# A change to a kernel

A Trainium2 kernel in raw Bass. Each change is traced through the code before it is run; then its result is given, and at the end why.

## The inputs

From the reference program:

~~~python
kernel_name = 'mk_xattn_ffn_d2_seqx_r8_2c94a7'
~~~

The reference program's inputs, by name, type and shape:

~~~text
x: float32 [32, 128, 128]
ctx_1024: float32 [32, 128, 128]
L0_xattn_Wq: float32 [128, 128]
L0_xattn_bq: float32 [128]
L0_xattn_Wk: float32 [128, 128]
L0_xattn_bk: float32 [128]
L0_xattn_Wv: float32 [128, 128]
L0_xattn_bv: float32 [128]
L0_xattn_Wo: float32 [128, 128]
L0_xattn_bo: float32 [128]
L0_ffn_clip_x: float32 [1]
L0_ffn_clip_down: float32 [1]
L0_ffn_w_gate: float32 [352, 128]
L0_ffn_w_up: float32 [352, 128]
L0_ffn_w_down: float32 [128, 352]
L1_xattn_Wq: float32 [128, 128]
L1_xattn_Wk: float32 [128, 128]
L1_xattn_Wv: float32 [128, 128]
L1_xattn_bv: float32 [128]
L1_xattn_Wo: float32 [128, 128]
L1_xattn_bo: float32 [128]
L1_ffn_gate_w: float32 [16, 128]
L1_ffn_expert_bias: float32 [16]
L1_ffn_w1: float32 [16, 128, 128]
L1_ffn_w2: float32 [16, 128, 128]
L1_ffn_w3: float32 [16, 128, 128]
L1_ffn_sw1: float32 [128, 128]
L1_ffn_sw2: float32 [128, 128]
L1_ffn_sw3: float32 [128, 128]
~~~

## The kernel

This version passes the check below. Parts that the changes do not touch are left out, as marked.

~~~python
from contextlib import ExitStack, contextmanager
import concourse.bass as bass
from concourse import mybir
F32 = mybir.dt.float32
F16 = mybir.dt.float16
BF16 = mybir.dt.bfloat16
ALU = mybir.AluOpType
ACT = mybir.ActivationFunctionType
AX = mybir.AxisListType
ABSMAX = bass.bass_isa.ReduceOp.absmax
P = 128
B = 32
S = 128
D = 128
H = 16
DK = D // H
HG = 4
NG = H // HG
CB = 4
CT = CB * S
NC = B // CB
NT = B * S
# ... lines 23 to 41 left out
def span(n, size):
    return slice(n * size, (n + 1) * size) if isinstance(n, int) else bass.ds(n * size, size)
def pipeline(eng, stages, peel=2):
    deepest = max(lag for lag, _ in stages)
    assert deepest <= peel and peel % 2 == 0
    for n in range(peel):
        for lag, stage in stages:
            if n >= lag:
                stage(n - lag, (n - lag) % 2)
    with every(eng, peel, NC, 2) as c:
        for u in range(2):
            for lag, stage in stages:
                stage(c + (u - lag) if u != lag else c, (u - lag) % 2)
    for n in range(NC, NC + deepest):
        for lag, stage in stages:
            if n - lag < NC:
                stage(n - lag, (n - lag) % 2)
def build(nc, x, ctxT, w, consts, outT):
    ds = bass.ds
    with ExitStack() as top:
# ... lines 62 to 65 left out
        X = sb("X", [P, B, D])
        XNT = sb("XNT", [P, NT])
        STATS = sb("STATS", [P, B, 6])
        MEAN = sb("MEAN", [P, B])
        RSTD = sb("RSTD", [P, B])
        tmpB = sb("tmpB", [P, 4, B])
# ... lines 72 to 87 left out
        QD = [half[:, n * 8192:(n + 1) * 8192].rearrange("p (g h t) -> p g h t", g=NG, h=HG) for n in (0, 1)]
        KD = [half[:, n * 8192:(n + 1) * 8192].rearrange("p (g h t) -> p g h t", g=NG, h=HG) for n in (2, 3)]
        QP = [half[:, 32768 + n * 2048:32768 + (n + 1) * 2048].rearrange("p (g t) -> p g t", g=NG) for n in (0, 1)]
        KP = [half[:, 36864 + n * 2048:36864 + (n + 1) * 2048].rearrange("p (g t) -> p g t", g=NG) for n in (0, 1)]
        bank = [top.enter_context(nc.psum_tensor(f"bank{n}", [P, 512], F32)) for n in range(8)]
# ... lines 93 to 127 left out
        def ln_transpose(tag, XN):
            normed, turned, kept = sem(f"normed_{tag}"), sem(f"turned_{tag}"), sem(f"xnt_kept_{tag}")
            FREE = 2
            with nc.Block() as block:
                @block.vector
                def _(dve):
                    with every(dve, 0, NC, 2) as c:
                        for u in range(2):
# ... lines 136 to 140 left out
                            ins.then_inc(normed, 1)
                @block.tensor
                def _(pe):
                    pe.sem_inc(turned, FREE)
                    with every(pe, 0, NC, 2) as c:
                        for u in range(2):
                            pe.wait_ge(normed, c + u + 1)
# ... lines 148 to 158 left out
        def projections(L, qk, vs):
            t = f"L{L}"
            with ExitStack() as own:
# ... lines 162 to 165 left out
                normed, turned, kept = sem(f"x_normed_{t}"), sem(f"x_turned_{t}"), sem(f"xnt_kept_{t}")
# ... lines 167 to 173 left out
                with nc.Block() as block:
                    @block.gpsimd
                    def _(pool):
                        def add_bias(n, u):
                            pool.wait_ge(normed, n + 1)
# ... lines 179 to 189 left out
                    def _(sp):
                        def load(n, u):
                            sp.wait_ge(v_mm, n + 1)
                            sp.dma_start(CX[:, u, :], ctxT[:, span(n, CT)]).then_inc(cx_in[u], 16)
                        def store(n, u):
                            sp.wait_ge(lo, n * 2 + (2 + 2 * FREE))
                            for part in range(4):
                                sp.dma_start(qk[part, :, span(n, CT)], HL[:, u, part, :]).then_inc(stored[u], 16)
                            sp.wait_ge(vc, n + (1 + FREE))
                            sp.dma_start(vs[:, span(n, CB * H * VW)], VS[:, u, :, :]).then_inc(stored[u], 16)
                        pipeline(sp, [(0, load), (2, store)])
                        for u in range(2):
                            sp.wait_ge(stored[u], 16 * NSTORE * (NC // 2 + 1))
                    @block.tensor
                    def _(pe):
                        def turn(n, u):
                            pe.wait_ge(normed, n + 1)
# ... lines 207 to 213 left out
                            pe.wait_ge(cx_in[u], (n - u) * 8 + 16)
                            nc.tensor.matmul(bank[4 * u + 1][:, :], WK[:, L, :], CX[:, u, :],
                                             start=True, stop=True).then_inc(k_mm, 1)
                            pe.wait_ge(vc, n + 1)
                            for j in range(CB):
                                ins = nc.tensor.matmul(bank[4 * u + 2][:, j * D:(j + 1) * D],
                                                       CX[:, u, j * S:(j + 1) * S], WV[:, L, :],
                                                       start=True, stop=True)
                            ins.then_inc(v_mm, 1)
                            pe.wait_ge(kept, n + (1 + FREE))
                            nc.tensor.matmul(bank[4 * u][:, :], WQ[:, L, :], XNT[:, span(n, CT)],
                                             start=True, stop=True).then_inc(q_mm, 1)
                        pe.sem_inc(v_mm, FREE)
                        pe.sem_inc(turned, FREE)
                        pipeline(pe, [(1, turn), (2, project)])
                    @block.scalar
                    def _(act):
                        def keep(n, u):
                            act.wait_ge(turned, n + (1 + FREE))
                            nc.scalar.copy(XNT[:, span(n, CT)], bank[4 * u + 3][:, :]).then_inc(kept, 1)
                        def halves(n, u):
                            act.wait_ge(stored[u], (n - u) * (16 * NSTORE // 2) + 16 * NSTORE)
                            act.wait_ge(k_mm, n + 1)
                            nc.scalar.activation(HL[:, u, 2, :], bank[4 * u + 1][:, :], ACT.Identity,
                                                 bias=bqk[:, L, 1:2]).then_inc(hi, 1)
                            act.wait_ge(v_mm, n + (1 + FREE))
                            nc.scalar.copy(VS[:, u, :, 0:DK],
                                           bank[4 * u + 2][:, :].rearrange("p (m d) -> p m d", d=DK)).then_inc(vc, 1)
                            act.wait_ge(q_mm, n + 1)
                            nc.scalar.activation(HL[:, u, 0, :], bank[4 * u][:, :], ACT.Identity,
                                                 bias=bqk[:, L, 0:1]).then_inc(hi, 1)
                        act.sem_inc(vc, FREE)
                        act.sem_inc(kept, FREE)
                        for u in range(2):
                            act.sem_inc(stored[u], 16 * NSTORE)
                        act.wait_ge(ones, 1)
                        pipeline(act, [(1, keep), (2, halves)])
                    @block.vector
                    def _(dve):
                        def normalise(n, u):
                            dve.wait_ge(turned, n + 1)
                            for j in range(CB):
                                b = span(n * CB + j, 1)
                                ins = nc.vector.tensor_scalar(XN[:, u, j, :], X[:, b, :], MEAN[:, b], RSTD[:, b],
                                                              ALU.subtract, ALU.mult)
                            ins.then_inc(normed, 1)
                        def lows(n, u):
                            for k, part in enumerate((1, 0)):
                                dve.wait_ge(hi, n * 2 + (k + 1))
                                nc.vector.scalar_tensor_tensor(
                                    HL[:, u, 2 * part + 1, :], bank[4 * u + part][:, :], bqk[:, L, part:part + 1],
                                    HL[:, u, 2 * part, :], ALU.add, ALU.subtract).then_inc(lo, 1)
                        dve.sem_inc(lo, 2 * FREE)
                        pipeline(dve, [(0, normalise), (2, lows)])
        def attention(L, qk, vs):
            t = f"L{L}"
            causal = L == 1
            with ExitStack() as own:
                def osb(name, shape, dt=F32):
                    return own.enter_context(nc.sbuf_tensor(f"{name}{L}", shape, dt))
                VR = osb("VR", [P, 2, CB, H, VW])
                M = osb("M", [P, 2, H])
                MT = osb("MT", [H, 2, S], F16)
                PT = osb("PT", [P, 4, HG * S])
                OT = osb("OT", [P, 2, HG * S])
                REC = osb("REC", [P, 2, H])
                OQ = osb("OQ", [P, 2, D])
                OF = osb("OF", [P, 2, S])
                max_in = [sem(f"maxima_operands_loaded{u}_{t}") for u in range(2)]
                prob_in = [sem(f"probs_operands_loaded{u}_{t}") for u in range(2)]
                s_mm, maxed = sem(f"scores_ready_{t}"), sem(f"maxima_taken_{t}")
                m_turned, m_kept = sem(f"maxima_turned_{t}"), sem(f"maxima_kept_{t}")
                m_in = [sem(f"maxima_row_loaded{u}_{t}") for u in range(2)]
                st_mm, exped = sem(f"scores_T_ready_{t}"), sem(f"probs_ready_{t}")
                pv = sem(f"pv_done_{t}")
                ot_kept, turned = sem(f"out_T_kept_{t}"), sem(f"out_turned_{t}")
                recd, normed = sem(f"denominators_inverted_{t}"), sem(f"out_normalised_{t}")
                of_turned, of_kept = sem(f"out_F_turned_{t}"), sem(f"out_F_kept_{t}")
                proj, added = sem(f"out_projected_{t}"), sem(f"residual_added_{t}")
                otz, hidden = sem(f"out_banks_zeroed_{t}"), sem(f"probs_hidden_{t}")
# ... lines 294 to 300 stand in the diff
                        step(s, s, False)
                    with every(eng, LO, HI, 8) as s0:
                        for u in range(8):
                            step(s0 + u if u else s0, (LO + u) % 8, True)
                    for s in range(HI, STEPS):
                        step(s, s % 8, False)
                def alive(s, loop, lag):
                    return loop or 0 <= s - lag < B
                def wait(eng, semaphore, s, loop, scale, offset):
                    if loop or scale * s + offset > 0:
                        eng.wait_ge(semaphore, s * scale + offset)
                with nc.Block() as block:
                    if causal:
                        @block.gpsimd
                        def _(pool):
                            def hide(s, r, loop, g):
                                probs = PT[:, g, :].rearrange("p (h t) -> p h t", h=HG)
                                wait(pool, exped, s, loop, NG, g + 1)
                                pool.sem_inc(taken, 1)
                                nc.gpsimd.affine_select(probs[:, :, 1:], probs[:, :, 1:], [[0, HG], [1, S - 1]],
                                                        ALU.is_gt, 0.0, base=1, channel_multiplier=-1)
                                nc.gpsimd.affine_select(probs[:, :, 0:1], probs[:, :, 0:1], [[0, HG], [0, 1]],
                                                        ALU.is_ge, 0.0, base=0,
# ... lines 324 to 331 stand in the diff
                        q_hi, q_lo, k_hi, k_lo = range(4)
                        def part_rows(n, c):
                            return qk[n].rearrange("(g r) t -> r g t", g=NG)[:, :, span(c, CT)]
                        def part_heads(n, c):
                            return qk[n].rearrange("(g h d) t -> h d g t", g=NG, h=HG)[:, :, :, span(c, CT)]
                        def maxima_loads(c, u):
                            loads = [(QP[u][0:R, :, :], part_rows(q_hi, c))]
                            for h in range(HG):
                                loads.append((KD[u][DK * h:DK * (h + 1), :, h, :], part_heads(k_hi, c)[h]))
                            return loads
                        def probs_loads(c, u):
                            loads = [(KP[u][R * n:R * (n + 1), :, :], part_rows(part, c))
                                     for n, part in enumerate((k_hi, k_lo, k_hi))]
                            for n, part in enumerate((q_hi, q_hi, q_lo)):
                                for h in range(HG):
                                    a = R * n + DK * h
                                    loads.append((QD[u][a:a + DK, :, h, :], part_heads(part, c)[h]))
                            return loads
                        def v_load(c, u):
                            return [(VR[:, u].rearrange("p b h v -> p (b h v)"), vs[:, span(c, CB * H * VW)])]
                        def issue(loads, semaphore):
                            for dst, src in loads:
                                sp.dma_start(dst, src).then_inc(semaphore, 16)
                        def store_maxima(s, r, loop):
                            u, tok = r // CB, slice(r % CB * S, (r % CB + 1) * S)
                            wait(sp, m_kept, s, loop, 1, 1)
# ... lines 358 to 384 stand in the diff
                            for u in (1, 0):
                                for i in range(CB):
                                    step(k if u else k + 1, i, u)
                        for i in range(CB):
                            step(NC - 1, i, 1, maxima=False, start=False)
                        store_maxima(B - 1, 7, False)
                    @block.tensor
                    def _(pe):
                        def scores(s, r, loop, g):
                            u, tok = r // CB, slice(r % CB * S, (r % CB + 1) * S)
                            if g == 0 and r % CB == 0:
                                wait(pe, max_in[u], s, loop, 2 * NMAX, 16 * NMAX - 2 * NMAX * r)
                            wait(pe, maxed, s, loop, NG, g - 1)
                            out = bank[g % 2][:, :]
                            if causal:
                                nc.tensor.matmul(out, identb, maskS, start=True, stop=False)
                            nc.tensor.matmul(out, QP[u][0:MROW, g, tok], KD[u][0:MROW, g, :, tok],
                                             start=not causal, stop=True).then_inc(s_mm, 1)
                        def scores_T(s, r, loop, g):
                            u, tok = r // CB, slice(r % CB * S, (r % CB + 1) * S)
                            if g == 0:
                                if r % CB == 0:
                                    wait(pe, prob_in[u], s, loop, 2 * NPROB, 16 * NPROB - 2 * NPROB * r)
                                wait(pe, m_in[r % 2], s, loop, 8, 16 - 8 * (r % 2))
                            wait(pe, exped, s, loop, NG, g - 1)
                            out = bank[2 + g % 2][:, :]
                            nc.tensor.matmul(out, KP[u][0:MROW + 1, g, tok], QD[u][0:MROW + 1, g, :, tok],
# ... lines 412 to 418 stand in the diff
                            if g == 0:
                                wait(pe, ot_kept, s, loop, 1, -1)
                            for h in range(HG):
                                ins = nc.tensor.matmul(bank[4 + r % 2][32 * h:32 * h + VW, g * S:(g + 1) * S],
                                                       VR[:, r // CB, r % CB, HG * g + h, :],
                                                       PT[:, g, h * S:(h + 1) * S], start=True, stop=True,
                                                       tile_position=(0, 32 * h))
# ... lines 426 to 433 stand in the diff
                                                          OT[:, r % 2, g * S:(g + 1) * S], identf[:, :])
                            ins.then_inc(turned, 1)
                        def turn_normed(s, r, loop):
                            wait(pe, normed, s, loop, 1, 1)
                            wait(pe, added, s, loop, 1, 0)
                            nc.tensor.transpose(bank[7][:, 0:S], OQ[:, r % 2, :], identf[:, :]).then_inc(of_turned, 1)
                        def project_out(s, r, loop):
                            wait(pe, of_kept, s, loop, 1, 1)
                            nc.tensor.matmul(bank[7][:, S:S + D], OF[:, r % 2, :], WO[:, L, :],
                                             start=True, stop=True).then_inc(proj, 1)
                        def step(s, r, loop):
                            def at(lag):
                                return s - lag if lag else s, (r - lag) % 8, loop
# ... lines 447 to 465 stand in the diff
                    def _(dve):
                        def normalise(s, r, loop):
                            wait(dve, turned, s, loop, 1, 1)
                            wait(dve, of_turned, s, loop, 1, -1)
                            out = bank[6][:, :].rearrange("p (h v) -> p h v", v=32)
                            nc.vector.reciprocal(REC[:, r % 2, :].unsqueeze(2), out[:, :, DK:DK + 1]).then_inc(recd, 1)
                            wait(dve, recd, s, loop, 1, 1)
                            nc.vector.tensor_tensor(OQ[:, r % 2, :].rearrange("p (h d) -> p h d", d=DK), out[:, :, 0:DK],
                                                    REC[:, r % 2, :].unsqueeze(2).to_broadcast([P, H, DK]),
                                                    ALU.mult).then_inc(normed, 1)
                        def maxima(s, r, loop, g):
                            if g == 0:
                                wait(dve, m_turned, s, loop, 1, -1)
                            wait(dve, s_mm, s, loop, NG, g + 1)
                            nc.vector.tensor_reduce(M[:, r % 2, HG * g:HG * (g + 1)],
                                                    bank[g % 2][:, :].rearrange("p (h t) -> p h t", t=S),
                                                    AX.X, ALU.max).then_inc(maxed, 1)
                        def residual(s, r, loop):
                            wait(dve, proj, s, loop, 1, 1)
                            xs = X[:, ds(s, 1), :].rearrange("p o d -> p (o d)") if loop else X[:, s, :]
                            st = STATS[:, ds(s, 1), :].rearrange("p o d -> p (o d)") if loop else STATS[:, s, :]
                            nc.vector.tensor_tensor(xs, bank[7][:, S:S + D], xs, ALU.add).then_inc(added, 1)
                            wait(dve, added, s, loop, 1, 1)
# ... lines 489 to 500 stand in the diff
                    @block.scalar
                    def _(act):
                        def probs(s, r, loop, g):
                            wait(act, st_mm, s, loop, NG, g + 1)
                            wait(act, pv, s, loop, NG, g - 3)
                            nc.scalar.activation(PT[:, g, :], bank[2 + g % 2][:, :], ACT.Exp,
                                                 scale=SCALE).then_inc(exped, 1)
                        def keep_maxima(s, r, loop):
                            wait(act, m_turned, s, loop, 1, 1)
                            wait(act, m_in[r % 2], s, loop, 8, -8 * (r % 2))
                            nc.scalar.mul(MT[:, r % 2, :], bank[6][0:H, 0:S], -1.0 / MSCALE).then_inc(m_kept, 1)
                        def keep_out_T(s, r, loop):
                            wait(act, pv, s, loop, NG, NG)
                            wait(act, turned, s, loop, 1, -1)
                            nc.scalar.copy(OT[:, r % 2, :], bank[4 + r % 2][:, :]).then_inc(ot_kept, 1)
                        def keep_out_F(s, r, loop):
                            wait(act, of_turned, s, loop, 1, 1)
                            wait(act, proj, s, loop, 1, -1)
                            nc.scalar.copy(OF[:, r % 2, :], bank[7][:, 0:S]).then_inc(of_kept, 1)
                        def step(s, r, loop):
# ... lines 521 to 535 stand in the diff
        SWX = sb("SWX", [P, 2 * NI])
        SACT = sb("SACT", [P, 2])
        INV = sb("INV", [P, 2])
        AMX = sb("AMX", [P, 2, 2])
        WGT = sb("WGT", [P, 2, INNER], BF16)
        WDT = sb("WDT", [P, NI, D], BF16)
        SDB = sb("SDB", [P, D])
        def ffn_weights():
            with ExitStack() as own:
                WR = own.enter_context(nc.sbuf_tensor("WR", [P, 2 * NI, D], F32))
                WDR = own.enter_context(nc.sbuf_tensor("WDR", [P, INNER], F32))
                clips = own.enter_context(nc.sbuf_tensor("clips", [P, 2], F32))
                ISW = own.enter_context(nc.sbuf_tensor("ISW", [P, 2 * NI + 1], F32))
                sd_diag = own.enter_context(nc.sbuf_tensor("sd_diag", [P, D], F32))
                ffn_in, clips_in, packed_in, x_in = (sem(f"{n}_loaded") for n in ("ffn_weights", "clips", "packed", "x"))
                expd, chain, quantised = sem("clips_exped"), sem("prep_chain"), sem("weights_quantised")
                turned, made, padded = sem("weights_turned"), sem("biases_made"), sem("short_tiles_padded")
                full = sum(rows == P for rows in ROWS)
                ffn = []
                for k, name in enumerate(("w_gate", "w_up")):
                    ffn.append((WR[:, NI * k:NI * k + full, :],
                                w[name][0:P * full, :].rearrange("(i p) d -> p i d", p=P)))
                    ffn.append((WR[0:ROWS[-1], NI * k + full, :], w[name][P * full:INNER, :]))
                ffn.append((WDR[:, :], w["w_down"]))
                packed_loads = [(packed[:, :], consts["packed"]), (packedb[:, :], consts["packedb"]),
                                (bor[:, :, :], w["bo"])]
                with nc.Block() as block:
                    @block.sync
                    def _(sp):
                        for n in range(NC):
                            sp.dma_start(X[:, CB * n:CB * (n + 1), :],
                                         x[CB * n:CB * (n + 1)].rearrange("b s d -> s b d")).then_inc(x_in, 16)
                    @block.gpsimd
                    def _(pool):
                        for k in range(2):
                            nc.gpsimd.memset(WR[ROWS[-1]:P, NI * k + NI - 1, :], 0.0).then_inc(padded, 1)
                        nc.gpsimd.memset(HBUF[ROWS[-1]:P, NI - 1, :], 0.0).then_inc(padded, 1)
                        pool.wait_ge(padded, 3)
                        nc.gpsimd.memset(ARENA[:, 0:ZEROED], 0.0)
                    @block.vector
                    def _(dve):
                        count = [0]
                        def link(ins):
                            count[0] += 1
                            ins.then_inc(chain, 1)
                            dve.wait_ge(chain, count[0])
                        nc.vector.memset(onesf[:, :], 1.0).then_inc(made, 1)
                        dve.wait_ge(ffn_in, 16 * len(ffn))
                        dve.wait_ge(padded, 2)
                        nc.vector.tensor_reduce(SW[:, 0:2 * NI], WR[:, :, :], AX.X, ALU.max, apply_absolute_value=True)
                        link(nc.vector.tensor_reduce(SW[:, 2 * NI:], WDR[:, :], AX.X, ALU.max, apply_absolute_value=True))
                        link(nc.vector.tensor_scalar(SW[:, :], SW[:, :], 1.0 / QMAX, None, ALU.mult))
                        link(nc.vector.reciprocal(ISW[:, :], SW[:, :]))
                        for k in range(2 * NI):
                            m = WR[0:ROWS[k % NI], k, :]
                            nc.vector.tensor_scalar(m, m, ISW[0:ROWS[k % NI], k:k + 1], MAGIC, ALU.mult, ALU.add)
                        link(nc.vector.tensor_scalar(WDR[:, :], WDR[:, :], ISW[:, 2 * NI:], MAGIC, ALU.mult, ALU.add))
                        nc.vector.tensor_scalar(WR[:, :, :], WR[:, :, :], MAGIC, QMAX, ALU.subtract,
                                                ALU.min).then_inc(quantised, 1)
                        nc.vector.tensor_scalar(WDR[:, :], WDR[:, :], MAGIC, QMAX, ALU.subtract,
                                                ALU.min).then_inc(quantised, 1)
                        dve.wait_ge(packed_in, 16 * len(packed_loads))
                        nc.vector.tensor_scalar(sd_diag[:, :], identf, SW[:, 2 * NI:], None, ALU.mult).then_inc(made, 1)
                        for L in range(2):
                            nc.vector.tensor_scalar(BVW[:, L, :], identf, 0.0, bvc[:, L:L + 1],
                                                    ALU.mult, ALU.add).then_inc(made, 1)
                        dve.wait_ge(x_in, 16 * NC)
                        for b in range(B):
                            nc.vector.bn_stats(STATS[:, b, :], X[:, b, :])
                        dve.wait_ge(expd, 1)
                        link(nc.vector.tensor_scalar(SIG[:, :], SIG[:, :], 1.0, None, ALU.add))
                        link(nc.vector.reciprocal(SIG[:, :], SIG[:, :]))
                    @block.scalar
                    def _(act):
                        for dst, src in ffn:
                            act.dma_start(dst, src).then_inc(ffn_in, 16)
                        for dst, src in packed_loads:
                            act.dma_start(dst, src).then_inc(packed_in, 16)
                        for n, name in enumerate(("clip_x", "clip_down")):
                            act.dma_start(clips[:, n:n + 1], w[name].partition_broadcast(P)).then_inc(clips_in, 16)
# ... lines 616 to 667 left out
        def normalise_and_amax(XN):
            chain, maxed, reduced, scaled = sem("x_normed"), sem("x_amax_part"), sem("x_amax_all"), sem("x_scale")
            STEP = 16
            with nc.Block() as block:
                @block.vector
                def _(dve):
                    with every(dve, 0, B, STEP) as b0:
# ... lines 675 to 679 left out
                    dve.wait_ge(chain, B // STEP)
# ... lines 681 to 836 left out
        def router(gscr):
            with ExitStack() as own:
# ... lines 839 to 842 left out
                T8 = osb("T8", [P, B, 8])
                RAW, BI, GT_, EQ, SC, SC2 = (osb(n, [P, B, E]) for n in ("RAW", "BI", "GTR", "EQ", "SC", "SC2"))
                CNT = osb("CNT", [P, B])
# ... lines 846 to 852 left out
                with nc.Block() as block:
                    @block.sync
                    def _(sp):
                        sp.dma_start(GW[:, :], w["gate_w"]).then_inc(gw_in, 16)
                        sp.dma_start(EB[:, :], w["expert_bias"].partition_broadcast(P)).then_inc(gw_in, 16)
                        for n, (a, b) in enumerate((("w1", "sw1"), ("w3", "sw3"), ("w2", "sw2"))):
                            dst = w_raw[:, n * n_w:(n + 1) * n_w].rearrange("p (e i) -> p e i", i=D)
                            sp.dma_start(dst[:, 0:E, :], w[a]).then_inc(w_in, 16)
                            sp.dma_start(dst[:, E, :], w[b]).then_inc(w_in, 16)
                        sp.wait_ge(g_kept, 1)
                        to = gscr.rearrange("e (T n k) -> n e T k", T=4, n=8)
                        for n in range(8):
                            sp.dma_start(to[n], GTT[E * n:E * (n + 1), :, :]).then_inc(g_out, 16)
                        sp.wait_ge(g_out, 16 * 8)
# ... lines 867 to 873 left out
                    def _(pe):
# ... lines 875 to 879 left out
                        for b in range(B):
# ... lines 881 to 902 left out
                    def _(dve):
# ... lines 904 to 908 left out
                        full = [P, B, E]
# ... lines 910 to 914 left out
                        for b in range(B):
# ... lines 916 to 941 left out
        def experts(gscr):
# ... lines 943 to 945 left out
            with ExitStack() as own:
# ... lines 947 to 962 left out
                def passes(eng, stages):
                    def one(c, first=False):
                        for j in range(ITEMS):
                            for lag, stage in stages:
                                if not first or j >= lag:
                                    stage(c, j - lag)
# ... lines 969 to 971 left out
                    for j in range(max(lag for lag, _ in stages)):
                        for lag, stage in stages:
                            if j < lag:
                                stage(NC, j - lag)
                def chunk(c, j):
                    return c + j // EN if j // EN else c
                with nc.Block() as block:
                    @block.sync
                    def _(sp):
                        def load(c, u):
                            tok = slice((c + u) * CT, (c + u + 1) * CT) if isinstance(c, int) else ds((c + u) * CT, CT)
                            sp.dma_start(G[u], gscr[:, tok].partition_broadcast(P)).then_inc(g_in[u], 16)
                        for u in range(2):
                            load(0, u)
                        with every(sp, 2, NC, 2) as c:
                            for u in range(2):
                                sp.wait_ge(hid, (c + (u - 1)) * EN + FREE)
# ... lines 989 to 1035 left out
                    def _(act):
# ... lines 1037 to 1048 left out
                        def make_hi(c, j):
# ... lines 1050 to 1053 left out
                            if j % EN == 4 and not (isinstance(c, int) and c == 0 and j == 4):
# ... lines 1055 to 1081 left out
        vs = [nc.dram_tensor(f"v_scratch{L}", [P, B * H * VW], F32, kind="Internal").ap() for L in range(2)]
# ... lines 1083 to 1099 left out
def kernel(**inputs):
# ... lines 1101 to 1136 left out
    return np.ascontiguousarray(r.results[0]["outT"].T).reshape(B, S, D)
~~~

## The check

Each version is built for the chip and then run in the instruction-level simulator with its race detector on. The run must end, and the outputs must be finite and agree with the reference within bounds. A version can fail by a data race, a semaphore race, a deadlock, NaN or inf, wrong values, a read of memory that it has not written, or a refusal by the build. The simulator fills memory that was never written with NaN and refuses most reads of bytes that still belong to an earlier tile.

## Change 1, to the kernel above

~~~diff
--- before.py
+++ after.py
@@ -294,7 +294,7 @@
                 taken = sem(f"probs_taken_{t}")
                 NMAX = 1 + HG
                 NPROB = 3 + 3 * HG + 1
-                STEPS = B + 5
+                STEPS = B + 6
                 LO, HI = 6, 30
                 def steps(eng, step):
                     for s in range(LO):
@@ -324,8 +324,8 @@
                                                         channel_multiplier=-1).then_inc(hidden, 1)
                             def step(s, r, loop):
                                 for g in range(NG):
-                                    if alive(s, loop, 2):
-                                        hide(s - 2, (r - 2) % 8, loop, g)
+                                    if alive(s, loop, 3):
+                                        hide(s - 3, (r - 3) % 8, loop, g)
                             steps(pool, step)
                     @block.sync
                     def _(sp):
@@ -358,27 +358,25 @@
                             sp.dma_start(QD[u][MROW:MROW + 1, :, :, tok].rearrange("p g h t -> p (g h) t"),
                                          MT[:, r % 2, :]).then_inc(m_in[r % 2], 16)
                         def step(k, i, u, maxima=True, start=True, finish=True):
+                            if i or not isinstance(k, int) or k:
+                                s, r = k * CB + (i - 1), (u * CB + i - 1) % 8
+                                store_maxima(s, r, not isinstance(k, int))
                             if maxima:
                                 if i == 0:
                                     sp.wait_ge(s_mm, k * (CB * NG))
                                 issue(maxima_loads(k + 1, 1 - u)[:2] if i == 0 else maxima_loads(k + 1, 1 - u)[i + 1:i + 2],
                                       max_in[1 - u])
-                            if i or not isinstance(k, int) or k:
-                                s, r = k * CB + (i - 1), (u * CB + i - 1) % 8
-                                store_maxima(s, r, not isinstance(k, int))
-                            if i < 2 and finish:
-                                issue(probs_loads(k, u)[8 + 4 * i:12 + 4 * i], prob_in[u])
-                            if i >= 2 and start:
-                                if i == 2:
-                                    sp.wait_ge(st_mm, k * (CB * NG))
-                                issue(probs_loads(k + 1, 1 - u)[4 * (i - 2):4 * (i - 1)], prob_in[1 - u])
+                            if i < 3 and finish:
+                                issue(probs_loads(k, u)[4 * i + 4:4 * i + 8], prob_in[u])
                             if i == 3 and start:
+                                sp.wait_ge(st_mm, k * (CB * NG))
+                                issue(probs_loads(k + 1, 1 - u)[0:4], prob_in[1 - u])
                                 sp.wait_ge(pv, k * (CB * NG))
                                 issue(v_load(k + 1, 1 - u), prob_in[1 - u])
                         issue(maxima_loads(0, 0), max_in[0])
                         issue(probs_loads(0, 0) + v_load(0, 0), prob_in[0])
                         issue(maxima_loads(1, 1), max_in[1])
-                        issue(probs_loads(1, 1)[:8] + v_load(1, 1), prob_in[1])
+                        issue(probs_loads(1, 1)[:4] + v_load(1, 1), prob_in[1])
                         for i in range(CB):
                             step(0, i, 0, maxima=False, start=False, finish=False)
                         with every(sp, 1, NC - 1, 2) as k:
@@ -412,7 +410,7 @@
                                              start=True, stop=True).then_inc(st_mm, 1)
                         def turn_maxima(s, r, loop):
                             wait(pe, maxed, s, loop, NG, NG)
-                            wait(pe, normed, s, loop, 1, -2)
+                            wait(pe, normed, s, loop, 1, -3)
                             nc.tensor.transpose(bank[6][0:H, 0:S], M[:, r % 2, :], identf[:, :]).then_inc(m_turned, 1)
                         def product_v(s, r, loop, g):
                             wait(pe, hidden if causal else exped, s, loop, NG, g + 1)
@@ -426,8 +424,8 @@
                             ins.then_inc(pv, 1)
                         def turn_out(s, r, loop):
                             wait(pe, ot_kept, s, loop, 1, 1)
-                            if loop or s + 2 < B:
-                                pe.wait_ge(m_kept, s + 3)
+                            if loop or s + 3 < B:
+                                pe.wait_ge(m_kept, s + 4)
                             wait(pe, normed, s, loop, 1, 0)
                             for g in range(NG):
                                 ins = nc.tensor.transpose(bank[6][:, g * S:(g + 1) * S],
@@ -447,19 +445,19 @@
                             for g in range(NG):
                                 if alive(s, loop, 0):
                                     scores(*at(0), g)
-                                if alive(s, loop, 2):
-                                    scores_T(*at(2), g)
+                                if alive(s, loop, 3):
+                                    scores_T(*at(3), g)
                                 if g == 1 and alive(s, loop, 1):
                                     turn_maxima(*at(1))
-                                if g == 0 and alive(s, loop, 5):
-                                    project_out(*at(5))
-                                if g == 3 and alive(s, loop, 4):
-                                    turn_normed(*at(4))
-                                lag = 3 if g < 2 else 2
+                                if g == 0 and alive(s, loop, 6):
+                                    project_out(*at(6))
+                                if g == 3 and alive(s, loop, 5):
+                                    turn_normed(*at(5))
+                                lag = 4 if g < 2 else 3
                                 if alive(s, loop, lag):
                                     product_v(*at(lag), (g + 2) % NG)
-                            if alive(s, loop, 3):
-                                turn_out(*at(3))
+                            if alive(s, loop, 4):
+                                turn_out(*at(4))
                         pe.wait_ge(otz, 2)
                         steps(pe, step)
                     @block.vector
@@ -489,12 +487,12 @@
                             nc.vector.bn_stats(st, xs)
                         def step(s, r, loop):
                             for g in range(NG):
-                                if g == 0 and alive(s, loop, 4):
-                                    normalise(s - 4, (r - 4) % 8, loop)
+                                if g == 0 and alive(s, loop, 5):
+                                    normalise(s - 5, (r - 5) % 8, loop)
                                 if alive(s, loop, 0):
                                     maxima(s, r, loop, g)
-                                if g == 0 and alive(s, loop, 5):
-                                    residual(s - 5, (r - 5) % 8, loop)
+                                if g == 0 and alive(s, loop, 6):
+                                    residual(s - 6, (r - 6) % 8, loop)
                         for n in (4, 5):
                             nc.vector.memset(bank[n][:, :], 0.0).then_inc(otz, 1)
                         steps(dve, step)
@@ -521,15 +519,15 @@
                             def at(lag):
                                 return s - lag if lag else s, (r - lag) % 8, loop
                             for g in range(NG):
-                                if alive(s, loop, 2):
-                                    probs(*at(2), g)
+                                if alive(s, loop, 3):
+                                    probs(*at(3), g)
                                 if g == 1:
                                     if alive(s, loop, 1):
                                         keep_maxima(*at(1))
-                                    if alive(s, loop, 3):
-                                        keep_out_T(*at(3))
-                            if alive(s, loop, 4):
-                                keep_out_F(*at(4))
+                                    if alive(s, loop, 4):
+                                        keep_out_T(*at(4))
+                            if alive(s, loop, 5):
+                                keep_out_F(*at(5))
                         steps(act, step)
         SIG = sb("SIG", [P, 2])
         SW = sb("SW", [P, 2 * NI + 1])
~~~

### Trace

1. Hunks in order.
- `STEPS` goes from B+5 to B+6, so 38; `LO, HI = 6, 30` stays.
- Pool `hide` moves from lag 2 to 3 (PT, `exped`, `hidden`).
- Sync `step`: `store_maxima` moves before the maxima loads. The tail of the probs loads becomes `[4*i+4:4*i+8]` for i<3. The head `[0:4]` and V are issued at i==3. The preload for chunk 1 becomes `[:4]`. This touches KP, QD, VR and `prob_in`.
- PE `turn_maxima` waits `normed` with -3, and `turn_out` waits `m_kept` s+4 (bank 6).
- PE lags: scores_T 3, product_v 4/3, turn_out 4, turn_normed 5, project_out 6.
- DVE lags: normalise 5, residual 6.
- ACT lags: probs 3, keep_out_T 4, keep_out_F 5.

2. Step ranges. The looped steps are 6..29. The deepest lag is 6, giving token 0 at s=6, and the shallowest gives 29, so treating all stages as alive is right. The last step is 37, where lag 6 gives token 31. The loop has 24 steps, a multiple of 8, and `(r - lag) % 8` keeps the slots. Index `ds(s,1)` in residual starts at 0, so it stays in bounds.

3. Do any looped waits turn negative? At s=6, keep_out_F has token 1 and `proj` >= 0, and normalise has token 1 and `of_turned` >= 0. Both are trivially true. `turn_maxima` has token 5 and normed >= 2. Nothing is below zero. Are the trivial waits safe? OQ slot 1 at token 1 is its first use. OF for token 1 is slot 1, also a first use. Bank 7 is covered by `of_turned` >= 2 for the read. Sound.

4. Bank 6 has two writers. `turn_maxima(s)` runs in PE step s+1 at g==1. The turn_out before it is at the end of step s, token s-4. That needs normed >= s-3, and the new line asks exactly this. `turn_out(s)` is in step s+4, and the last turn_maxima before it is token s+3. ACT must have read it, so m_kept >= s+4, as written. At s=28 the guard 31<32 gives m_kept >= 32. At s=29 no further turn_maxima exists, and 32 was already awaited. `normed` >= s protects against the previous turn_out. The bank has no open pair of engines, which matters because the Trainium skill's PSUM page says two engines on one bank and quadrant collide.

5. Bank 7. Step t: project_out(t-6) at g=0, after of_kept t-5; residual(t-6) reads it; turn_normed(t-5) at g=3 waits added >= t-5, which is residual(t-6). DVE reaches it after normalise(t-5), which needs turn_out(t-5) from PE step t-1. The relative distances among these stages are unchanged.

6. PT and banks 2..5. probs(s,g) needs pv 4s+g-3. For g=2 this is product_v(s-1,2) at PE step s+3, g=0, while probs(s,2) is in ACT step s+3. scores_T(s,g) waits exped 4s+g-1. product_v with g<2 takes lag 4 and (g+2)%4 = 2,3; with g>=2 it takes lag 3 and 0,1. keep_out_T(s) in ACT step s+4 waits pv 4s+4, raised at PE step s+4, g=1. No cycle appears. Pool uses lag 3 with exped of the same token.

7. Probs load coverage. `probs_loads` has 3+12 = 15 entries. Head [0:4], then i=0 [4:8], i=1 [8:12], i=2 [12:16], which is 3. That is 15, plus V = 16 = NPROB. Chunk 0 preloads 15+1 with finish=False. Chunk 1 preloads 4+1 and takes 11 in step(1, 0..2). Chunks 2..7 take the head at (k-1,3) for k-1 = 1..6. Chunk 7 has start=False and finish=True, which is complete. The wait at s=4,r=4 is 256; at s=8,r=0 it is 512. They match.

8. Are slots overwritten too early? The head for chunk k+1 goes to the slot of chunk k-1 after `st_mm` >= 16k, which is all of chunk k-1's scores_T. At k=1: st_mm 16, token 3, PE step 6. The rest for chunk k+1 comes later on the same queue. V waits pv >= 16k, all of chunk k-1. The maxima row of token 4k+4 is stored at (k+1,1), also after that st_mm wait. Row MROW lies beside the rows the loads write, going by `a = R*n + DK*h`; R and MROW are defined in left-out lines, and the change does not touch them.

9. Does moving `store_maxima` first cause a hang? At (k,0), store(4k-1) waits m_kept 4k, ACT step 4k. Then `s_mm` >= 16k is satisfied by PE step 4k-1. Loads for chunk k+1 finish issuing at (k,3), after m_kept 4k+3. Scores(4k+4) need them in PE step 4k+4. ACT reaches keep_maxima(4k+2) after probs(4k,0..1), which need scores_T(4k) in PE step 4k+3, which need the probs loads issued at (k,2) after m_kept 4k+2. That comes from ACT step 4k+2, earlier. No circle.

10. The waits at (k,3). st_mm 16k arrives in PE step 4k+2. pv 16k arrives in PE step 4k+3, g=1, after product_v(4k-1,3). Before it stand turn_maxima(4k+2), wanting normed 4k-1: token 4k-2, turned at the end of step 4k+2. That turn_out wants m_kept 4k+2. All earlier than anything SP holds back. What SP holds back is store(4k+3), needed by scores_T(4k+3) in step 4k+6 and keep_maxima(4k+5), ACT step 4k+6. Closed. With k=1: pv 16 in step 7, store(7) needed in step 10.

11. Semaphore races on `m_in`. The Trainium skill's DMA page warns that two DMAs in flight on one semaphore fill each other's count. store(s+2) follows keep_maxima(s+2), which waits m_in[r%2] >= 8(s+2)-8(r%2): for s=0 that is 16, store(0) complete. The same wait guards MT. keep_maxima(s+2) also follows probs(s,0), so PE has passed its m_in wait for s. For `prob_in[u]`, chunk k+2's first increment follows st_mm 16(k+1), later than PE's wait for chunk k; V likewise. `max_in` keeps its s_mm guard.

12. Drain. SP ends with (7,3) and store(31), which waits m_kept 32 from ACT step 32; scores_T(31) is in step 34. The X update for token 31 is in step 37. No sum or operand changes, so arithmetic and space stay as they were.

13. Weighing. Every lag moved together, with the two bank 6 thresholds and the load schedule. The riskiest new access is turn_maxima's write to bank 6 one token further from normalise, closed by `wait(pe, normed, s, loop, 1, -3)`. The next is the late load tail at (k,2), closed by the full `prob_in` wait. No fault is found, so a pass is forecast.

Verdict before the run: it passes the check (chance of passing: 91 in 100).

### Result

The version failed with a data race.

~~~text
PsumBankConflict: PSUM bank conflict (core 0): PE WRITE(bank6) and the earlier Activation READ(bank6) both use PSUM bank 6, partitions 0-31, and nothing orders them: the earlier instruction is Activation instruction #52 and engine PE is only synchronized with Activation instructions through #51.
Prior Instruction I-2608 : ACT Activation wait:S[maxima_turned_L0]>=1 out=[dt.float16@MT0_set:[[256, 16], [1, 128]]] in=[dt.float32@bank6_set:[[512, 16], [1, 128]], 0, -0.0009765625, 0] func=ActivationFunctionType.Identity  update:S[maxima_kept_L0]++1
Current Instruction I-1075 :  PE Matmult wait:S[maxima_taken_L0]>=8 out=[dt.float32@bank6_set:[[512, 16], [1, 128]]] in=[dt.float32@packed_set:[[1158, 128], [1, 128]], dt.float32@M0_set+16:[[32, 128], [1, 16]]] start_tensor_calc=True stop_tensor_calc=True is_transpose=True tile_size=(128, 32) tile_position=(0, 0)  update:S[maxima_turned_L0]++1
~~~

## Trying a fix

PE's wait of 8 on `maxima_taken_L0` marks `turn_maxima(1)`, in step 2. It overwrites bank 6 while Activation's `keep_maxima(0)`, whose wait is 1 on `maxima_turned_L0`, may still read it. `turn_maxima` itself waits only for `maxed` and `normed`. Before the change, `scores_T(0)` at lag 2 preceded it in step 2 and waited for `m_in[0]` to reach 16, hence for `m_kept` 1. The change to `scores_T(*at(3), g)` moved that to step 3. The first `turn_out` ends step 4, so step 4 of the trace assumed a guard absent in steps 2 to 4: tokens 1, 2 and 3 get `m_kept` of only 0, 1 and 2-1+1=2, where token 3 needs 3. A repair can demand `m_kept >= s` at the write itself, covering all three.

~~~diff
--- before.py
+++ after.py
@@ -412,4 +412,5 @@
                             wait(pe, maxed, s, loop, NG, NG)
                             wait(pe, normed, s, loop, 1, -3)
+                            wait(pe, m_kept, s, loop, 1, 0)
                             nc.tensor.transpose(bank[6][0:H, 0:S], M[:, r % 2, :], identf[:, :]).then_inc(m_turned, 1)
                         def product_v(s, r, loop, g):
~~~

`m_kept >= s` means `keep_maxima(s-1)` has read bank 6 before `turn_maxima(s)` writes it. From token 4 on, `turn_out(s-4)` already asks for that count. The risk is a circle: `keep_maxima(s-1)` stands in ACT step s behind `probs(s-3, 0..1)`, whose scores PE issued in step s, before this write in step s+1. Counts and space stay unchanged. Another ordering that rested on lag 2 could still show, so some doubt remains. Chance of passing: 88 in 100.

The patched version passed the check.

The run bears out that `turn_maxima` lacked order after `keep_maxima`; the patched version was not run on a chip. "tokens 1, 2 and 3" is false for 3: `scores_T(1, g=0)` waits `exped` 4+0-1 = 3, so `probs(0, 2)`, issued after `keep_maxima(2)`, has ended. Only steps 2 and 3, with the writes of tokens 1 and 2, were open, so a repair had to cover those two alone. The wait cures the fault; later it repeats order already held. No part of the change is given up, and no other printed place needs mending.

## Why change 1 failed

By the Trainium skill's PSUM page, a TensorE write meeting a ScalarE read in one bank and quadrant raises an error and mostly corrupts the read. An early write could also replace token 0's maxima.

In the passing kernel, `scores_T` for token s-1 waited for its `m_in` row, stored only after `m_kept` >= s, just ahead of `turn_maxima(s)`. That indirect cover reached every token from 1 on.

The trace in hindsight. Step 4 went wrong. It concluded "The bank has no open pair of engines" after testing `turn_maxima` only against `turn_out` and `normed`. `m_kept` was checked only for `turn_out`'s write; the pair `turn_maxima(s)` after `keep_maxima(s-1)` was never tested, and the first steps were not walked through for it.

Step 13 carries the error on. "Every lag moved together" is false, since `turn_maxima` and `keep_maxima` kept lag 1 while `scores_T` moved to 3. The wait it names as closing the riskiest access protects against DVE's read, not Activation's, and is not emitted for tokens 0 to 3. The patched version adds the missing wait beside it.

The counts of step 7, NPROB = 16 and the `prob_in` thresholds 256 and 512, hold on recount.

To carry over. When some stages of a software pipeline get a larger lag and others sharing a buffer or a PSUM bank do not, check each access against the earlier conflicting accesses on every engine, in the prologue too, and find which wait carried that order, even if it sat in a stage that moved.
